# Folded four-layer linear chain with LoRA, quantised weights and top-two experts

A Trainium2 kernel in raw Bass, and a series of changes to it. Each change is traced through the code, then its result is given.

The kernel first folds the layers' weight matrices, each with the identity added and W1 quantised to a codebook with a LoRA delta, into one product held as a high and a low part in `h_hi` and `h_lo`. It then takes `x` in tiles of 128 rows, multiplies each tile by that product, adds LoRA terms chosen by label, and applies a top-two expert gate. The sync engine issues the loads and stores, the tensor engine multiplies into the PSUM buffers `acc` and `aux`, the scalar engine evacuates and makes high parts, the vector engine makes low parts, quantises and gates, and the Pool engine adds identities and copies the selected LoRA slices. Each engine runs its own program, and only semaphore counts order an access on one engine after an access on another. SBUF and PSUM buffers are reused in halves or slots, so every reuse depends on such a count.

## The kernel

This version passes the check below.

~~~python
from contextlib import ExitStack
from math import factorial
import concourse.bass as bass
from concourse import mybir
ALU = mybir.AluOpType
ACT = mybir.ActivationFunctionType
AX = mybir.AxisListType
F32 = mybir.dt.float32
F32R = mybir.dt.float32r
I32 = mybir.dt.int32
U32 = mybir.dt.uint32
P = 128
LOG2E = 1.4426950408889634
LN2_HIGH = 0.693359375
LN2_LOW = -2.12194440054690583e-4
ROUND = 1.5 * (1 << 23)
EXP_TERMS = 8
EXP_LOW, EXP_HIGH = -87.0, 88.0
BANK = 512
class Chain:
    def __init__(self, eng, sem):
        self.eng, self.sem, self.n = eng, sem, 0
    def __call__(self, instruction):
        instruction.then_inc(self.sem, 1)
        self.n = self.n + 1
        self.eng.wait_ge(self.sem, self.n)
def build(nc, x, lab0, codebook, lab2, lab7, W0, A0, B0, W1, scale_log, A1, B1, W2, A2, B2, W3, Wr, A3, B3, out):
    BATCH, SEQ, D = x.shape
    LABELS, _, R = A0.shape
    R1 = A1.shape[0]
    E, RE, _ = A3.shape
    ER = E * RE
    KT = D // P
    G1 = scale_log.shape[1]
    LEVELS = codebook.shape[0]
    TILES = BATCH * SEQ // P
    PER_BATCH = SEQ // P
    C_H, C_LOGIT, C_LOW2 = D, D + ER, D + ER + E
    C_ALL = C_LOW2 + LABELS * R
    NR = ER + E
    assert (D, PER_BATCH, D // G1, ER, KT, LEVELS, R1, R) == (1024, 2, P, P, 8, 8, 64, 32)
    W_IN = (C_LOW2, C_ALL, C_ALL)
    STEP0 = (0, KT + 1, 2 * KT + 1)
    PASSES = 3 * KT + 2
    HALF = KT // 2
    def chunks(width):
        return [(c, min(width, c + BANK)) for c in range(0, width, BANK)]
    with ExitStack() as ctx:
        def sb(name, shape, dt=F32, stack=ctx):
            return stack.enter_context(nc.sbuf_tensor(name, shape, dt))
        def sem(name):
            return ctx.enter_context(nc.semaphore(name))
        h_hi = sb("h_hi", [P, KT, C_ALL], F32R)
        h_lo = sb("h_lo", [P, KT, C_ALL], F32R)
        ident = sb("ident", [P, P])
        bp = sb("bp", [2 * R, C_ALL])
        b2raw, b0raw = sb("b2raw", [P, KT, R]), sb("b0raw", [P, KT, R])
        b2h, b2l = sb("b2h", [P, KT, R], F32R), sb("b2l", [P, KT, R], F32R)
        b0h, b0l = sb("b0h", [P, KT, R], F32R), sb("b0l", [P, KT, R], F32R)
        scale, rscale = sb("scale", [P, KT, G1]), sb("rscale", [P, KT, G1])
        exp_t, exp_n = sb("exp_t", [P, 2, KT, G1]), sb("exp_n", [P, KT, G1], I32)
        book = sb("book", [P, LEVELS])
        steps = sb("steps", [P, LEVELS])
        thr = sb("thr", [P, LEVELS])
        tmp8 = sb("tmp8", [P, 2 * LEVELS])
        labi = sb("labi", [1, 2 * BATCH], I32)
        labf = sb("labf", [1, 4 * BATCH])
        labu = sb("labu", [1, 2 * BATCH], I32)
        lab7i = sb("lab7i", [P, BATCH], I32)
        lab7f = sb("lab7f", [P, BATCH])
        iota_i = sb("iota_i", [P, E], I32)
        iota_f = sb("iota_f", [P, E])
        bias7 = sb("bias7", [P, BATCH, E])
        first = ExitStack()
        g = sb("g", [P, KT, C_ALL], F32, first)
        w1_st = sb("w1_st", [P, 2, KT, P], F32, first)
        w1_eff = sb("w1_eff", [P, HALF, KT, P], F32, first)
        ldelta = sb("ldelta", [P, KT, P], F32, first)
        qtmp = sb("qtmp", [P, KT, P], F32, first)
        a1 = sb("a1", [R1, D], F32, first)
        b1t = sb("b1t", [R1, D], F32, first)
        w_hi = sb("w_hi", [P, 2, KT, P], F32R, first)
        w_lo = sb("w_lo", [P, 2, KT, P], F32R, first)
        w_st = sb("w_st", [P, 2, KT, P], F32, first)
        first.close()
        second = ctx
        vb_hi, vb_lo = sb("vb_hi", [2 * R, C_LOW2], F32R), sb("vb_lo", [2 * R, C_LOW2], F32R)
        c_hi, c_lo = sb("c_hi", [R, LABELS * R], F32R), sb("c_lo", [R, LABELS * R], F32R)
        tsel_h, tsel_l = sb("tsel_h", [2 * R, 2, P], F32R), sb("tsel_l", [2 * R, 2, P], F32R)
        out_sb = sb("out_sb", [P, 2, D])
        v_sb = sb("v_sb", [P, P])
        vt_h, vt_l = sb("vt_h", [2 * R, P], F32R), sb("vt_l", [2 * R, P], F32R)
        vm_h, vm_l = sb("vm_h", [2 * R, P], F32R), sb("vm_l", [2 * R, P], F32R)
        hg = sb("hg", [P, E, RE])
        hgt_h, hgt_l = sb("hgt_h", [P, P], F32R), sb("hgt_l", [P, P], F32R)
        gate = sb("gate", [P, 96])
        top_i = sb("top_i", [P, 8], U32)
        used = 2 * C_LOW2 + 2 * LABELS * R + 4 * P + 2 * D + P + 4 * P + P + 2 * P + 96 + 8
        sb("pad", [P, KT * C_ALL - used])
        a0_raw = sb("a0_raw", [P, KT, LABELS * R])
        a0_hi, a0_lo = sb("a0_hi", [P, KT, LABELS * R], F32R), sb("a0_lo", [P, KT, LABELS * R], F32R)
        b3_raw = sb("b3_raw", [P, KT, E, RE])
        b3_hi, b3_lo = sb("b3_hi", [P, D], F32R), sb("b3_lo", [P, D], F32R)
        sel_hi, sel_lo = sb("sel_hi", [P, 2, KT, 2 * R], F32R), sb("sel_lo", [P, 2, KT, 2 * R], F32R)
        sb("pad2", [P, 10 * D - 3 * KT * LABELS * R - 3 * D - 4 * KT * 2 * R])
        xt_hi, xt_lo = sb("xt_hi", [P, 2, KT, P], F32R), sb("xt_lo", [P, 2, KT, P], F32R)
        x_st = sb("x_st", [P, 2, D])
        acc = ctx.enter_context(nc.psum_tensor("acc", [P, 2, 3 * BANK], F32))
        aux = ctx.enter_context(nc.psum_tensor("aux", [P, 2 * BANK], F32))
        V0 = D + NR
        w3_in = [sem(f"w3_in{k}") for k in range(KT)]
        small_in, bank_in, a3_in, a2_in = sem("small_in"), sem("book_in"), sem("a3_in"), sem("a2_in")
        w_in = [sem(f"w_in{i}") for i in range(2)]
        w1_in = [sem(f"w1_in{i}") for i in range(2)]
        a0_in, b3_in = sem("a0_in"), sem("b3_in")
        x_in = [sem(f"x_in{i}") for i in range(2)]
        out_done = [sem(f"out_done{i}") for i in range(2)]
        made = sem("made")
        w3_eye = sem("w3_eye")
        w3_t = sem("w3_t")
        split_hi = sem("split_hi")
        h_ready = sem("h_ready")
        h_used = sem("h_used")
        acc_done = sem("acc_done")
        acc_free = sem("acc_free")
        w_eye = sem("w_eye")
        w_hi_done = sem("w_hi_done")
        w_split = sem("w_split")
        b_hi, b_split = sem("b_hi"), sem("b_split")
        b1_t = sem("b1_t")
        tables = sem("tables")
        ld_done, aux_free = sem("ld_done"), sem("aux_free")
        v_ready, n_ready = sem("v_ready"), sem("n_ready")
        q_ready, q_sum, w1e_done = sem("q_ready"), sem("q_sum"), sem("w1e_done")
        dve_chain = sem("dve_chain")
        a0_hd, a0_done = sem("a0_hd"), sem("a0_done")
        b3_t, b3_hd, b3_done = sem("b3_t"), sem("b3_hd"), sem("b3_done")
        vb_hd, vb_done = sem("vb_hd"), sem("vb_done")
        zeroed = sem("zeroed")
        x_tr, x_hd, x_split = sem("x_tr"), sem("x_hd"), sem("x_split")
        sel_ready = sem("sel_ready")
        main_done = sem("main_done")
        v_out, v_tr, v_hd, v_split = sem("v_out"), sem("v_tr"), sem("v_hd"), sem("v_split")
        mix_done, m_hd, m_split = sem("mix_done"), sem("m_hd"), sem("m_split")
        logits_seen = sem("logits_seen")
        r_done, d_ready, e_ready = sem("r_done"), sem("d_ready"), sem("e_ready")
        hg_ready, g_tr, g_hd, g_split = sem("hg_ready"), sem("g_tr"), sem("g_hd"), sem("g_split")
        o_done, o_act, o_dve = sem("o_done"), sem("o_act"), sem("o_dve")
        GLINKS = 10
        SELS = 6
        x_rows = x.rearrange("b s d -> (b s) d")
        out_rows = out.rearrange("b s d -> (b s) d")
        def slices(w):
            return w.rearrange("(k p) i -> p k i", p=P)
        def wait_tile_used(eng, j, k):
            last = STEP0[j] + KT - 1 + (j != 1)
            if k < KT - 1:
                eng.wait_ge(h_used, (KT - 1) * last + k + 1)
            else:
                eng.wait_ge(acc_done, last + 1)
        def tile_schedule(eng, tile):
            tile(0, 0, 0, False, True)
            tile(1, 0, 1, True, True)
            with eng.Fori(1, BATCH - 1) as b:
                for h in range(2):
                    tile(b * 2 + h, b, h, True, True)
            tile(TILES - 2, BATCH - 1, 0, True, True)
            tile(TILES - 1, BATCH - 1, 1, True, False)
            tile(TILES, BATCH, 0, True, None)
        block = ctx.enter_context(nc.Block())
        @block.sync
        def _(sp):
            for h in range(2):
                sp.sem_inc(out_done[h], 16)
            for k in range(KT):
                sp.dma_start(g[:, :, k * P:(k + 1) * P], slices(W3)[:, :, k * P:(k + 1) * P]).then_inc(w3_in[k], 16)
                if k == 0:
                    sp.dma_start(w1_eff[:, 0].rearrange("p k i -> p (k i)"),
                                 A3.rearrange("e r d -> (e r) d")).then_inc(a3_in, 16)
                    sp.dma_start(w1_eff[0:E, 1].rearrange("p k i -> p (k i)"), Wr).then_inc(a3_in, 16)
            for u in range(2):
                sp.dma_start(w_st[:, u], slices(W2)[:, :, u * P:(u + 1) * P]).then_inc(w_in[u], 16)
            sp.dma_start(book[:], codebook.rearrange("(a c) -> a c", a=1).to_broadcast([P, LEVELS])).then_inc(bank_in, 16)
            sp.dma_start(scale[:], scale_log.rearrange("(k p) g a -> p k (g a)", p=P)).then_inc(bank_in, 16)
            sp.dma_start(w1_eff[:, 2, 0:HALF].rearrange("p k i -> p (k i)").rearrange("p (k r) -> p k r", r=R1),
                         B1.rearrange("(k p) r -> p k r", p=P)).then_inc(bank_in, 16)
            sp.dma_start(a1[:], A1).then_inc(bank_in, 16)
            for m in range(2):
                sp.dma_start(w1_st[:, m], slices(W1)[:, :, m * P:(m + 1) * P]).then_inc(w1_in[m], 16)
            sp.dma_start(labi[0:1, 0:BATCH], lab0.rearrange("(a c) -> a c", a=1)).then_inc(small_in, 16)
            sp.dma_start(labi[0:1, BATCH:], lab2.rearrange("(a c) -> a c", a=1)).then_inc(small_in, 16)
            sp.dma_start(lab7i[:], lab7.rearrange("(a c) -> a c", a=1).to_broadcast([P, BATCH])).then_inc(small_in, 16)
            sp.dma_start(b2raw[:], B2.rearrange("(k p) r -> p k r", p=P)).then_inc(small_in, 16)
            sp.dma_start(b0raw[:], B0.rearrange("(k p) r -> p k r", p=P)).then_inc(small_in, 16)
            for l in range(LABELS):
                sp.dma_start(g[:, :, C_LOW2 + l * R:C_LOW2 + (l + 1) * R],
                             A2[l].rearrange("(k p) r -> p k r", p=P)).then_inc(a2_in, 16)
            def load_w(W, i, h, cols, need):
                sp.wait_ge(w_split, need)
                sp.dma_start(w_st[:, h], slices(W)[:, :, cols]).then_inc(w_in[h], 16)
            def load_w1(h, cols, need):
                sp.wait_ge(q_ready, need)
                sp.dma_start(w1_st[:, h], slices(W1)[:, :, cols]).then_inc(w1_in[h], 16)
            for h in range(2):
                load_w(W2, 1, h, bass.ds((2 + h) * P, P), h + 1)
            with sp.Fori(0, HALF // 2) as i:
                for h in range(2):
                    m = i * 2 + h
                    load_w1(h, bass.ds(m * P + 2 * P, P), m + 1)
                    load_w(W2, i, h, bass.ds(m * P + 4 * P, P), m + 3)
            for h in range(2):
                load_w(W0, 0, h, bass.ds(h * P, P), KT - 1 + h)
            for h in range(2):
                load_w1(h, bass.ds((6 + h) * P, P), 5 + h)
            sp.wait_ge(w_split, 2 * KT)
            for l in range(LABELS):
                sp.dma_start(a0_raw[:, :, l * R:(l + 1) * R], A0[l].rearrange("(k p) r -> p k r", p=P)).then_inc(a0_in, 16)
            for e in range(E):
                sp.dma_start(b3_raw[:, :, e], B3[e].rearrange("(k p) r -> p k r", p=P)).then_inc(b3_in, 16)
            with sp.Fori(0, KT // 2 - 1) as i:
                for h in range(2):
                    m = i * 2 + h
                    load_w(W0, i, h, bass.ds(m * P + 2 * P, P), m + 2 * KT + 1)
            sp.wait_ge(w_split, 3 * KT)
            for t in range(2):
                sp.dma_start(x_st[:, t], x_rows[t * P:(t + 1) * P, :]).then_inc(x_in[t], 16)
            def tile_io(t, h, load, store):
                if load:
                    sp.wait_ge(x_tr, t * 2 + 2)
                    sp.dma_start(x_st[:, h], x_rows[bass.ds(t * P + 2 * P, P), :]).then_inc(x_in[h], 16)
                if store:
                    sp.wait_ge(o_act, t + 1)
                    sp.wait_ge(o_dve, t + 1)
                    sp.dma_start(out_rows[bass.ds(t * P, P), :], out_sb[:, h]).then_inc(out_done[h], 16)
            tile_io(0, 0, True, False)
            tile_io(1, 1, True, False)
            with sp.Fori(0, TILES // 2 - 2) as i:
                for h in range(2):
                    t = i * 2 + h
                    tile_io(t + 2, h, True, False)
                    tile_io(t, h, False, True)
            for t in range(TILES - 4, TILES):
                tile_io(t, t % 2, False, True)
            for h in range(2):
                sp.wait_ge(out_done[h], 16 * (TILES // 2 + 1))
        @block.gpsimd
        def _(pool):
            def add_eye(tile, m):
                return pool.tensor_tensor(tile[:, m, :], tile[:, m, :], ident[:], ALU.add)
            pool.sem_inc(q_sum, 1)
            pool.memset(ident[:], 0.0).then_inc(made, 1)
            pool.wait_ge(made, 1)
            pool.affine_select(out=ident[:], in_=ident[:], compare_op=ALU.not_equal, fill=1.0, base=0,
                               pattern=[[-1, P]], channel_multiplier=1).then_inc(made, 1)
            pool.iota(iota_i[:], pattern=[[1, E]], base=0, channel_multiplier=0).then_inc(made, 1)
            pool.wait_ge(made, 3)
            for k in range(KT):
                pool.wait_ge(w3_in[k], 16)
                add_eye(g[:, :, k * P:(k + 1) * P], k).then_inc(w3_eye, 1)
            def eye_w(h, m, load):
                pool.wait_ge(w_in[h], 16 * load)
                add_eye(w_st[:, h], m).then_inc(w_eye, 1)
            def quant_in(m, h, load, sl):
                pool.wait_ge(w1_in[h], 16 * load)
                pool.wait_ge(aux_free, m + 2)
                pool.tensor_tensor(w1_st[:, h], w1_st[:, h], ldelta[:], ALU.add).then_inc(v_ready, 1)
                pool.wait_ge(v_ready, m + 1)
                pool.wait_ge(tables, 1)
                pool.tensor_tensor(w1_st[:, h], w1_st[:, h], rscale[:, :, bass.ds(m, 1)].to_broadcast([P, KT, P]),
                                   ALU.mult).then_inc(n_ready, 1)
            def quant_out(m, slot):
                pool.wait_ge(q_ready, m + 1)
                pool.tensor_tensor(w1_eff[:, slot], w1_eff[:, slot], ldelta[:], ALU.add).then_inc(q_sum, 1)
                pool.wait_ge(q_sum, m + 2)
                add_eye(w1_eff[:, slot], m).then_inc(w1e_done, 1)
            for h in range(2):
                eye_w(h, h, 1)
            with pool.Fori(0, HALF // 2) as i:
                for h in range(2):
                    m = i * 2 + h
                    quant_in(m, h, i + 1, m)
                    eye_w(h, m + 2, i + 2)
                    quant_out(m, m)
            for m in range(HALF, KT):
                eye_w(m % 2, (m + 2) % KT, m // 2 + 2)
            with pool.Fori(0, HALF // 2) as i:
                for h in range(2):
                    m = i * 2 + h
                    quant_in(m + HALF, h, i + 1 + HALF // 2, m)
                    quant_out(m + HALF, m)
            for m in range(2, KT):
                eye_w(m % 2, m, KT // 2 + m // 2 + 1)
            pool.wait_ge(h_ready, 4 * KT)
            pool.memset(v_sb[:], 0.0).then_inc(zeroed, 1)
            pool.memset(tsel_h[:].bitcast(F32), 0.0).then_inc(zeroed, 1)
            pool.memset(tsel_l[:].bitcast(F32), 0.0).then_inc(zeroed, 1)
            pool.wait_ge(zeroed, 3)
            for s in range(2):
                pool.tensor_copy(tsel_h[:, s, 0:2 * R], ident[0:2 * R, 0:2 * R]).then_inc(zeroed, 1)
            pool.wait_ge(zeroed, 5)
            pool.wait_ge(a0_done, 1)
            pool.wait_ge(vb_done, 2)
            def select(t, b, h, first_use):
                l0 = pool.value_load(labu[0:1, bass.ds(b, 1)], min_val=0, max_val=LABELS - 1)
                l2 = pool.value_load(labu[0:1, bass.ds(b + BATCH, 1)], min_val=0, max_val=LABELS - 1)
                if not first_use:
                    pool.wait_ge(main_done, t - 1)
                    pool.wait_ge(mix_done, t - 1)
                for dst, src in ((tsel_h[0:R, h, R:2 * R], c_hi[:, bass.ds(l2 * R, R)]),
                                 (tsel_l[0:R, h, R:2 * R], c_lo[:, bass.ds(l2 * R, R)]),
                                 (sel_hi[:, h, :, 0:R], a0_hi[:, :, bass.ds(l0 * R, R)]),
                                 (sel_lo[:, h, :, 0:R], a0_lo[:, :, bass.ds(l0 * R, R)]),
                                 (sel_hi[:, h, :, R:2 * R], h_hi[:, :, bass.ds(l2 * R + C_LOW2, R)]),
                                 (sel_lo[:, h, :, R:2 * R], h_lo[:, :, bass.ds(l2 * R + C_LOW2, R)])):
                    pool.tensor_copy(dst, src).then_inc(sel_ready, 1)
            for h in range(2):
                select(h, 0, h, True)
            with pool.Fori(1, BATCH) as b:
                for h in range(2):
                    select(b * 2 + h, b, h, False)
        @block.scalar
        def _(act):
            act.sem_inc(acc_free, 2)
            act.wait_ge(small_in, 80)
            act.mul(b2h[:], b2raw[:], 0.5).then_inc(b_hi, 1)
            act.mul(b0h[:], b0raw[:], 0.5).then_inc(b_hi, 1)
            for k in range(KT):
                act.wait_ge(w3_t, k + 1)
                act.copy(h_hi[:, k, 0:C_LOW2], acc[:, k % 2, 0:C_LOW2]).then_inc(split_hi, 1)
            act.wait_ge(b1_t, 1)
            act.mul(b1t[:], aux[0:R1, :], 0.5).then_inc(aux_free, 1)
            def high(src, s, h, ready, count):
                act.wait_ge(ready, count)
                act.copy(w_hi[:, h], src).then_inc(w_hi_done, 1)
            def copy_delta(m):
                act.wait_ge(ld_done, m + 1)
                act.wait_ge(q_sum, m + 1)
                act.copy(ldelta[:], aux[:, :].rearrange("p (k i) -> p k i", k=KT)).then_inc(aux_free, 1)
            def evacuate(j, m, slot):
                act.copy(g[:, m, 0:W_IN[j]], acc[:, slot, 0:W_IN[j]]).then_inc(acc_free, 1)
            def turn(j):
                act.wait_ge(acc_free, 2 + STEP0[j] + KT)
                if j == 0:
                    act.wait_ge(a2_in, 16 * LABELS)
                for k in range(KT):
                    wait_tile_used(act, j, k)
                    act.copy(h_hi[:, k, :], g[:, k, :]).then_inc(split_hi, 1)
            high(w_st[:, 0], 0, 0, w_eye, 1)
            high(w_st[:, 1], 1, 1, w_eye, 2)
            def step(j, m, h, src, ready, count, delta=None):
                if delta is not None:
                    copy_delta(delta)
                act.wait_ge(acc_done, m + (STEP0[j] + 1))
                if src is not None:
                    high(src, None, h, ready, count)
                evacuate(j, m, (STEP0[j] + h) % 2)
            with act.Fori(0, HALF // 2) as i:
                for h in range(2):
                    m = i * 2 + h
                    step(0, m, h, w_st[:, h], w_eye, m + 3, delta=m)
            for m in (4, 5):
                step(0, m, m % 2, w_st[:, m % 2], w_eye, m + 3)
            for m in (6, 7):
                step(0, m, m % 2, w1_eff[:, m - 6], w1e_done, m - 5)
            turn(0)
            act.wait_ge(acc_done, KT + 1)
            act.copy(bp[R:2 * R, 0:C_LOW2], acc[0:R, 0, 0:C_LOW2]).then_inc(acc_free, 1)
            with act.Fori(0, HALF // 2) as i:
                for h in range(2):
                    m = i * 2 + h
                    step(1, m, h, w1_eff[:, i * (-2) + (2 + h)], w1e_done, m + 3, delta=m + HALF)
            for m in (4, 5):
                step(1, m, m % 2, w1_eff[:, m - 2], w1e_done, m + 3)
            for m in (6, 7):
                step(1, m, m % 2, w_st[:, m % 2], w_eye, KT + m - 5)
            turn(1)
            act.wait_ge(a0_in, 16 * LABELS)
            act.copy(a0_hi[:], a0_raw[:]).then_inc(a0_hd, 1)
            with act.Fori(0, KT // 2 - 1) as i:
                for h in range(2):
                    m = i * 2 + h
                    step(2, m, h, w_st[:, h], w_eye, m + (KT + 3))
            act.wait_ge(b3_t, 1)
            act.copy(b3_hi[:], aux[:, :]).then_inc(b3_hd, 1)
            for m in (6, 7):
                step(2, m, m % 2, None, None, None)
            def x_high(t, h, half):
                act.wait_ge(x_tr, t * 2 + (half + 1))
                act.copy(xt_hi[:, h, half * HALF:(half + 1) * HALF, :],
                         aux[:, 0:BANK].rearrange("p (k i) -> p k i", k=HALF)).then_inc(x_hd, 1)
            x_high(0, 0, 0)
            turn(2)
            act.wait_ge(acc_done, PASSES)
            act.copy(bp[0:R, :], acc[0:R, 1, 0:C_ALL]).then_inc(acc_free, 1)
            act.wait_ge(acc_free, 2 + PASSES)
            act.wait_ge(h_ready, 4 * KT)
            act.copy(c_hi[:], bp[0:R, C_LOW2:C_ALL]).then_inc(vb_hd, 1)
            act.copy(vb_hi[:], bp[:, 0:C_LOW2]).then_inc(vb_hd, 1)
            x_high(0, 0, 1)
            def tile(t, b, h, finish, ahead):
                if finish:
                    act.wait_ge(v_tr, t)
                    act.copy(vt_h[:], aux[0:2 * R, BANK:BANK + P]).then_inc(v_hd, 1)
                if ahead:
                    if finish:
                        act.wait_ge(main_done, t)
                    x_high(t + 1, 1 - h, 0)
                if finish:
                    act.wait_ge(mix_done, t)
                    act.copy(vm_h[:], aux[0:2 * R, BANK + P:BANK + 2 * P]).then_inc(m_hd, 1)
                    act.wait_ge(d_ready, t)
                    act.activation(gate[:, 24:25], gate[:, 25:26], ACT.Exp).then_inc(e_ready, 1)
                if ahead:
                    x_high(t + 1, 1 - h, 1)
                if finish:
                    act.wait_ge(g_tr, t)
                    act.copy(hgt_h[:], aux[:, BANK + 2 * P:BANK + 3 * P]).then_inc(g_hd, 1)
                    act.wait_ge(o_done, t)
                    act.wait_ge(out_done[1 - h], (b + h) * 16)
                    act.copy(out_sb[:, 1 - h, 0:BANK], acc[:, 1 - h, 0:BANK]).then_inc(o_act, 1)
            tile_schedule(act, tile)
        @block.vector
        def _(dve):
            link = Chain(dve, dve_chain)
            dve.wait_ge(bank_in, 64)
            link(dve.tensor_scalar(tmp8[:, 0:LEVELS], book[:], -1.0, None, ALU.mult))
            link(dve.tensor_tensor(tmp8[:, 0:LEVELS], tmp8[:, 0:LEVELS], book[:], ALU.max))
            link(dve.tensor_reduce(tmp8[:, 8:9], tmp8[:, 0:LEVELS], AX.X, ALU.max))
            link(dve.tensor_scalar(tmp8[:, 9:10], tmp8[:, 8:9], 1e-8, None, ALU.max))
            link(dve.reciprocal(tmp8[:, 10:11], tmp8[:, 9:10]))
            link(dve.tensor_scalar(book[:], book[:], tmp8[:, 10:11], None, ALU.mult))
            link(dve.tensor_tensor(thr[:, 0:7], book[:, 0:7], book[:, 1:8], ALU.add))
            link(dve.tensor_scalar(thr[:, 0:7], thr[:, 0:7], 0.5, None, ALU.mult))
            link(dve.tensor_tensor(steps[:, 0:7], book[:, 1:8], book[:, 0:7], ALU.subtract))
            def th(j):
                return thr[:, j:j + 1]
            link(dve.tensor_tensor(th(1), th(1), th(3), ALU.min))
            link(dve.tensor_tensor(th(5), th(5), th(3), ALU.max))
            link(dve.tensor_tensor(th(0), th(0), th(1), ALU.min))
            link(dve.tensor_tensor(th(6), th(6), th(5), ALU.max))
            link(dve.tensor_scalar(th(2), th(2), th(1), th(3), ALU.max, ALU.min))
            link(dve.tensor_scalar(th(4), th(4), th(3), th(5), ALU.max, ALU.min))
            xs, n_f, r_, p_ = scale[:], rscale[:], exp_t[:, 0], exp_t[:, 1]
            link(dve.tensor_scalar(xs, xs, EXP_LOW, EXP_HIGH, ALU.max, ALU.min))
            link(dve.tensor_scalar(n_f, xs, LOG2E, ROUND, ALU.mult, ALU.add))
            link(dve.tensor_scalar(n_f, n_f, ROUND, None, ALU.subtract))
            link(dve.scalar_tensor_tensor(out=r_, in0=n_f, scalar=-LN2_HIGH, in1=xs, op0=ALU.mult, op1=ALU.add))
            link(dve.scalar_tensor_tensor(out=r_, in0=n_f, scalar=-LN2_LOW, in1=r_, op0=ALU.mult, op1=ALU.add))
            link(dve.tensor_scalar(p_, r_, 1.0 / factorial(EXP_TERMS), None, ALU.mult))
            for d in range(EXP_TERMS - 1, 0, -1):
                link(dve.scalar_tensor_tensor(out=p_, in0=p_, scalar=1.0 / factorial(d), in1=r_,
                                              op0=ALU.add, op1=ALU.mult))
            link(dve.tensor_scalar(p_, p_, 1.0, None, ALU.add))
            link(dve.tensor_scalar(n_f, n_f, 127.0, float(1 << 23), ALU.add, ALU.mult))
            link(dve.tensor_copy(exp_n[:], n_f))
            link(dve.tensor_tensor(xs, p_, exp_n[:].bitcast(F32), ALU.mult))
            dve.reciprocal(rscale[:], xs).then_inc(tables, 1)
            dve.wait_ge(small_in, 80)
            nb = 2 * BATCH
            link(dve.tensor_copy(labf[:, 0:nb], labi[:]))
            link(dve.tensor_scalar(labf[:, nb:], labf[:, 0:nb], 0.0, float(LABELS), ALU.is_lt, ALU.mult))
            link(dve.tensor_tensor(labf[:, 0:nb], labf[:, 0:nb], labf[:, nb:], ALU.add))
            link(dve.tensor_scalar(labf[:, 0:nb], labf[:, 0:nb], 0.0, LABELS - 1.0, ALU.max, ALU.min))
            dve.tensor_copy(labu[:], labf[:, 0:nb]).then_inc(tables, 1)
            dve.wait_ge(made, 3)
            link(dve.tensor_copy(iota_f[:], iota_i[:]))
            link(dve.tensor_copy(lab7f[:], lab7i[:]))
            for b in range(BATCH):
                last = dve.tensor_scalar(bias7[:, b, :], iota_f[:], lab7f[:, b:b + 1], 5.0, ALU.is_equal, ALU.mult)
            link(last)
            for n, (raw, hi, lo) in enumerate(((b2raw, b2h, b2l), (b0raw, b0h, b0l))):
                dve.wait_ge(b_hi, n + 1)
                dve.scalar_tensor_tensor(out=lo[:], in0=raw[:], scalar=0.5, in1=hi[:].bitcast(F32),
                                         op0=ALU.mult, op1=ALU.subtract).then_inc(b_split, 1)
            for k in range(KT):
                dve.wait_ge(split_hi, k + 1)
                dve.tensor_tensor(h_lo[:, k, 0:C_LOW2], acc[:, k % 2, 0:C_LOW2], h_hi[:, k, 0:C_LOW2].bitcast(F32),
                                  ALU.subtract).then_inc(h_ready, 1)
            def low(src, h, count):
                dve.wait_ge(w_hi_done, count)
                dve.tensor_tensor(w_lo[:, h], src, w_hi[:, h].bitcast(F32), ALU.subtract).then_inc(w_split, 1)
            low(w_st[:, 0], 0, 1)
            low(w_st[:, 1], 1, 2)
            def quantise(m, h, slot):
                n = w1_st[:, h]
                q = w1_eff[:, slot]
                dve.wait_ge(n_ready, m + 1)
                link(dve.tensor_scalar(q, n, th(0), steps[:, 0:1], ALU.is_gt, ALU.mult))
                for j in range(1, LEVELS - 1):
                    link(dve.tensor_scalar(qtmp[:], n, th(j), steps[:, j:j + 1], ALU.is_gt, ALU.mult))
                    link(dve.tensor_tensor(q, q, qtmp[:], ALU.add))
                dve.scalar_tensor_tensor(out=q, in0=q, scalar=book[:, 0:1],
                                         in1=scale[:, :, bass.ds(m, 1)].to_broadcast([P, KT, P]),
                                         op0=ALU.add, op1=ALU.mult).then_inc(q_ready, 1)
            def step(j, m, h, src, count):
                dve.wait_ge(acc_done, m + (STEP0[j] + 1))
                low(src, h, count)
            def turn(j):
                for k in range(KT):
                    wait_tile_used(dve, j, k)
                    dve.wait_ge(split_hi, KT * (j + 1) + k + 1)
                    dve.tensor_tensor(h_lo[:, k, :], g[:, k, :], h_hi[:, k, :].bitcast(F32),
                                      ALU.subtract).then_inc(h_ready, 1)
            per = 2 * (1 + 2 * (LEVELS - 2))
            at = link.n
            with dve.Fori(0, HALF // 2) as i:
                link.n = i * per + at
                for h in range(2):
                    m = i * 2 + h
                    quantise(m, h, m)
                    step(0, m, h, w_st[:, h], m + 3)
            link.n = at + per * (HALF // 2)
            for m in (4, 5):
                step(0, m, m % 2, w_st[:, m % 2], m + 3)
            for m in (6, 7):
                step(0, m, m % 2, w1_eff[:, m - 6], m + 3)
            turn(0)
            at = link.n
            with dve.Fori(0, HALF // 2) as i:
                link.n = i * per + at
                for h in range(2):
                    m = i * 2 + h
                    dve.wait_ge(w_split, m + (KT + 1))
                    quantise(m + HALF, h, m)
                    step(1, m, h, w1_eff[:, i * (-2) + (2 + h)], m + (KT + 3))
            link.n = at + per * (HALF // 2)
            for m in (4, 5):
                step(1, m, m % 2, w1_eff[:, m - 2], m + KT + 3)
            for m in (6, 7):
                step(1, m, m % 2, w_st[:, m % 2], m + KT + 3)
            turn(1)
            dve.wait_ge(a0_hd, 1)
            dve.tensor_tensor(a0_lo[:], a0_raw[:], a0_hi[:].bitcast(F32), ALU.subtract).then_inc(a0_done, 1)
            with dve.Fori(0, KT // 2 - 1) as i:
                for h in range(2):
                    m = i * 2 + h
                    step(2, m, h, w_st[:, h], m + (2 * KT + 3))
            dve.wait_ge(b3_hd, 1)
            dve.tensor_tensor(b3_lo[:], aux[:, :], b3_hi[:].bitcast(F32), ALU.subtract).then_inc(b3_done, 1)
            def x_low(t, h, half):
                dve.wait_ge(x_hd, t * 2 + (half + 1))
                ks = slice(half * HALF, (half + 1) * HALF)
                dve.tensor_tensor(xt_lo[:, h, ks, :], aux[:, 0:BANK].rearrange("p (k i) -> p k i", k=HALF),
                                  xt_hi[:, h, ks, :].bitcast(F32), ALU.subtract).then_inc(x_split, 1)
            x_low(0, 0, 0)
            turn(2)
            dve.wait_ge(vb_hd, 2)
            dve.tensor_tensor(c_lo[:], bp[0:R, C_LOW2:C_ALL], c_hi[:].bitcast(F32), ALU.subtract).then_inc(vb_done, 1)
            dve.tensor_tensor(vb_lo[:], bp[:, 0:C_LOW2], vb_hi[:].bitcast(F32), ALU.subtract).then_inc(vb_done, 1)
            x_low(0, 0, 1)
            dve.wait_ge(zeroed, 3)
            def tile(t, b, h, finish, ahead):
                s = 1 - h
                if finish:
                    dve.wait_ge(main_done, t)
                    dve.tensor_copy(v_sb[:, 0:2 * R], acc[:, s, V0:V0 + 2 * R]).then_inc(v_out, 1)
                    dve.wait_ge(v_hd, t)
                    dve.tensor_tensor(vt_l[:], aux[0:2 * R, BANK:BANK + P], vt_h[:].bitcast(F32),
                                      ALU.subtract).then_inc(v_split, 1)
                if ahead:
                    x_low(t + 1, s, 0)
                if finish:
                    dve.wait_ge(m_hd, t)
                    dve.tensor_tensor(vm_l[:], aux[0:2 * R, BANK + P:BANK + 2 * P], vm_h[:].bitcast(F32),
                                      ALU.subtract).then_inc(m_split, 1)
                    lg, top, idx, g0, g1 = (gate[:, 8 * n:8 * n + 8] for n in (0, 1, 2, 4, 5))
                    link.n = t * GLINKS + (base - GLINKS)
                    dve.wait_ge(r_done, t)
                    link(dve.tensor_tensor(lg, acc[:, s, C_LOGIT:C_LOW2], bias7[:, b - 1 + h, :], ALU.add))
                    dve.sem_inc(logits_seen, 1)
                    link(dve.max(top, lg))
                    dve.tensor_tensor(gate[:, 25:26], gate[:, 9:10], gate[:, 8:9], ALU.subtract).then_inc(d_ready, 1)
                    link(dve.max_index(top_i[:], top, lg))
                    link(dve.tensor_copy(idx[:, 0:2], top_i[:, 0:2]))
                    dve.wait_ge(e_ready, t)
                    link(dve.tensor_scalar(gate[:, 26:27], gate[:, 24:25], 1.0, 0.5, ALU.add, ALU.mult))
                    link(dve.reciprocal(gate[:, 27:28], gate[:, 26:27]))
                    link(dve.tensor_scalar(gate[:, 28:29], gate[:, 27:28], gate[:, 24:25], None, ALU.mult))
                    link(dve.tensor_scalar(g0, iota_f[:], idx[:, 0:1], gate[:, 27:28], ALU.is_equal, ALU.mult))
                    link(dve.tensor_scalar(g1, iota_f[:], idx[:, 1:2], gate[:, 28:29], ALU.is_equal, ALU.mult))
                    link(dve.tensor_tensor(g0, g0, g1, ALU.add))
                    dve.tensor_tensor(hg[:], acc[:, s, C_H:C_LOGIT].rearrange("p (e r) -> p e r", e=E),
                                      g0.unsqueeze(2).to_broadcast([P, E, RE]), ALU.mult).then_inc(hg_ready, 1)
                if ahead:
                    x_low(t + 1, s, 1)
                if finish:
                    dve.wait_ge(g_hd, t)
                    dve.tensor_tensor(hgt_l[:], aux[:, BANK + 2 * P:BANK + 3 * P], hgt_h[:].bitcast(F32),
                                      ALU.subtract).then_inc(g_split, 1)
                    dve.wait_ge(o_done, t)
                    dve.wait_ge(out_done[s], (b + h) * 16)
                    dve.tensor_copy(out_sb[:, s, BANK:D], acc[:, s, BANK:D]).then_inc(o_dve, 1)
            base = link.n
            tile_schedule(dve, tile)
        @block.tensor
        def _(pe):
            def turn_tile(dst, src, **kw):
                return pe.transpose(dst, src, ident[0:src.shape[0], 0:src.shape[0]])
            pe.wait_ge(made, 2)
            pe.wait_ge(a3_in, 32)
            for k in range(KT):
                pe.wait_ge(w3_eye, k + 1)
                if k >= 2:
                    pe.wait_ge(h_ready, k - 1)
                for n in range(KT):
                    turn_tile(acc[:, k % 2, n * P:(n + 1) * P], g[:, n, k * P:(k + 1) * P])
                turn_tile(acc[:, k % 2, C_H:C_LOGIT], w1_eff[:, 0, k, :])
                turn_tile(acc[:, k % 2, C_LOGIT:C_LOW2], w1_eff[0:E, 1, k, :]).then_inc(w3_t, 1)
            pe.wait_ge(bank_in, 64)
            b1 = w1_eff[:, 2, 0:HALF].rearrange("p k i -> p (k i)").rearrange("p (k r) -> p k r", r=R1)
            for k in range(KT):
                last = turn_tile(aux[0:R1, k * P:(k + 1) * P], b1[:, k, :])
            last.then_inc(b1_t, 1)
            def delta(m):
                pe.wait_ge(aux_free, m + 1)
                for k in range(KT):
                    last = pe.matmul(aux[:, k * P:(k + 1) * P], b1t[:, k * P:(k + 1) * P],
                                     a1[:, bass.ds(m * P, P)], start=True, stop=True)
                last.then_inc(ld_done, 1)
            def one_pass(j, slot, w_h, w_l, rows):
                width = W_IN[j]
                for k in range(KT):
                    pe.wait_ge(h_ready, KT * j + k + 1)
                    for n, (a, b) in enumerate(((w_h, h_hi), (w_h, h_lo), (w_l, h_hi))):
                        for c0, c1 in chunks(width):
                            last = pe.matmul(acc[0:rows, slot, c0:c1], a[:, k, :], b[:, k, c0:c1],
                                             start=(k == 0 and n == 0), stop=(k == KT - 1 and n == 2))
                    last.then_inc(h_used if k < KT - 1 else acc_done, 1)
            def step(j, m, h):
                pe.wait_ge(w_split, m + (KT * j + 1))
                pe.wait_ge(acc_free, m + (STEP0[j] + 1))
                one_pass(j, (STEP0[j] + h) % 2, w_hi[:, h], w_lo[:, h], P)
            pe.wait_ge(h_ready, KT)
            for j in range(2):
                with pe.Fori(0, HALF // 2) as i:
                    for h in range(2):
                        m = i * 2 + h
                        delta(m + j * HALF)
                        step(j, m, h)
                with pe.Fori(HALF // 2, KT // 2) as i:
                    for h in range(2):
                        step(j, i * 2 + h, h)
                if j == 0:
                    pe.wait_ge(b_split, 2)
                    pe.wait_ge(acc_free, KT + 1)
                    one_pass(0, 0, b2h, b2l, R)
            with pe.Fori(0, KT // 2 - 1) as i:
                for h in range(2):
                    step(2, i * 2 + h, h)
            pe.wait_ge(b3_in, 16 * E)
            pe.wait_ge(aux_free, KT + 1)
            for k in range(KT):
                last = turn_tile(aux[:, k * P:(k + 1) * P], b3_raw[:, k].rearrange("p e r -> p (e r)"))
            last.then_inc(b3_t, 1)
            for m in (6, 7):
                step(2, m, m % 2)
            def x_turn(t, h, half, load):
                pe.wait_ge(x_in[h], 16 * load)
                if not isinstance(t, int) or t or half:
                    pe.wait_ge(x_split, t * 2 + half)
                for k in range(HALF):
                    kk = half * HALF + k
                    last = turn_tile(aux[:, k * P:(k + 1) * P], x_st[:, h, kk * P:(kk + 1) * P])
                last.then_inc(x_tr, 1)
            pe.wait_ge(b3_done, 1)
            x_turn(0, 0, 0, 1)
            pe.wait_ge(acc_free, PASSES)
            one_pass(2, 1, b0h, b0l, R)
            x_turn(0, 0, 1, 1)
            pe.wait_ge(h_ready, 4 * KT)
            def three(dst, a, b, start=False, stop=False, **kw):
                (ah, al), (bh, bl) = a, b
                for n, (p, q) in enumerate(((ah, bh), (ah, bl), (al, bh))):
                    last = pe.matmul(dst, p, q, start=start and n == 0, stop=stop and n == 2, skip_group_check=True)
                return last
            def tile(t, b, h, finish, ahead):
                s = 1 - h
                def big(k):
                    for n, (a, b) in enumerate(((xt_hi, h_hi), (xt_hi, h_lo), (xt_lo, h_hi))):
                        for c0, c1 in chunks(D):
                            pe.matmul(acc[:, h, c0:c1], a[:, h, k, :], b[:, k, c0:c1],
                                      start=(k == 0 and n == 0), stop=False, skip_group_check=True)
                def small(k):
                    for n, (a, b, c) in enumerate(((xt_hi, h_hi, sel_hi), (xt_hi, h_lo, sel_lo), (xt_lo, h_hi, sel_hi))):
                        pe.matmul(acc[:, h, C_H:C_LOW2], a[:, h, k, :], b[:, k, C_H:C_LOW2],
                                  start=(k == 0 and n == 0), stop=False, skip_group_check=True)
                        last = pe.matmul(acc[:, h, V0:V0 + 2 * R], a[:, h, k, :], c[:, h, k, :],
                                         start=False, stop=(k == KT - 1 and n == 2), skip_group_check=True)
                    return last
                if ahead is not None:
                    pe.wait_ge(x_split, t * 2 + 2)
                    if finish:
                        if not isinstance(t, int) or t >= 2:
                            pe.wait_ge(o_act, t - 1)
                            pe.wait_ge(o_dve, t - 1)
                            pe.wait_ge(hg_ready, t - 1)
                for k in range(KT):
                    if ahead is not None:
                        big(k)
                        if finish:
                            if k == 0:
                                pe.wait_ge(sel_ready, t * SELS + SELS)
                            last = small(k)
                    if finish and k == 0:
                        pe.wait_ge(v_out, t)
                        turn_tile(aux[:, BANK:BANK + P], v_sb[:]).then_inc(v_tr, 1)
                    if ahead and k == 1:
                        x_turn(t + 1, s, 0, b + 1 + h)
                    if finish and k == 2:
                        pe.wait_ge(v_split, t)
                        three(aux[:, BANK + P:BANK + 2 * P], (tsel_h[:, s], tsel_l[:, s]), (vt_h[:], vt_l[:]),
                              True, True).then_inc(mix_done, 1)
                    if finish and k == 3:
                        pe.wait_ge(m_split, t)
                        three(acc[:, s, C_H:C_LOW2], (vm_h[:], vm_l[:]),
                              (vb_hi[:, C_H:C_LOW2], vb_lo[:, C_H:C_LOW2]), stop=True).then_inc(r_done, 1)
                        for c0, c1 in chunks(D):
                            three(acc[:, s, c0:c1], (vm_h[:], vm_l[:]), (vb_hi[:, c0:c1], vb_lo[:, c0:c1]))
                    if ahead and k == 4:
                        x_turn(t + 1, s, 1, b + 1 + h)
                    if finish and k == 5:
                        pe.wait_ge(hg_ready, t)
                        turn_tile(aux[:, BANK + 2 * P:BANK + 3 * P],
                                  hg[:].rearrange("p e r -> p (e r)")).then_inc(g_tr, 1)
                    if finish and k == 6:
                        pe.wait_ge(g_split, t)
                        for c0, c1 in chunks(D):
                            done = three(acc[:, s, c0:c1], (hgt_h[:], hgt_l[:]), (b3_hi[:, c0:c1], b3_lo[:, c0:c1]),
                                         stop=True)
                        done.then_inc(o_done, 1)
                if ahead is not None:
                    if not finish:
                        pe.wait_ge(sel_ready, SELS)
                        for k in range(KT):
                            last = small(k)
                    last.then_inc(main_done, 1)
            tile_schedule(pe, tile)
    return nc
_INS = ['x', 'itok_B_0_4', 'condB_codebook', 'itok_B_0_2', 'itok_B_0_7', 'L0_cond_weight', 'L0_cond_lora_A',
        'L0_cond_lora_B_w', 'L1_cond_weight', 'L1_cond_scale_log', 'L1_cond_lora_A', 'L1_cond_lora_B',
        'L2_cond_W', 'L2_cond_lora_A', 'L2_cond_lora_B_w', 'L3_cond_W', 'L3_cond_Wr', 'L3_cond_A', 'L3_cond_B']
def kernel(**inputs):
    import numpy as _np
    import concourse.bacc as _bacc
    from concourse import mybir as _mybir
    from concourse.bass_utils import run_bass_kernel_spmd as _run
    nc = _bacc.Bacc("TRN2", target_bir_lowering=False, num_devices=1)
    arrays, args = {}, []
    for name in _INS:
        a = _np.ascontiguousarray(inputs[name])
        arrays[f"in_{name}_dram"] = a
        args.append(nc.dram_tensor(f"in_{name}_dram", a.shape, _mybir.dt.from_np(a.dtype), kind="ExternalInput").ap())
    shape = inputs['x'].shape
    args.append(nc.dram_tensor("out_0_dram", shape, _mybir.dt.float32, kind="ExternalOutput").ap())
    build(nc, *args)
    r = _run(nc, [arrays], core_ids=[0])
    return r.results[0]["out_0_dram"]
~~~

## The check

Each version is built for the chip and then run in the instruction-level simulator with its race detector on. The run must end, and the outputs must be finite and agree with the reference within bounds. A version can fail by a data race (a PSUM bank conflict among them), a semaphore race, a deadlock, NaN or inf, wrong values, a read of memory that it has not written, or a refusal by the build. The simulator fills memory that was never written with NaN and refuses most reads of bytes that still belong to an earlier tile.

## Change 1, to the kernel above

~~~diff
--- before.py
+++ after.py
@@ -271,7 +271,7 @@
             def quant_out(m, slot):
                 pool.wait_ge(q_ready, m + 1)
                 pool.tensor_tensor(w1_eff[:, slot], w1_eff[:, slot], ldelta[:], ALU.add).then_inc(q_sum, 1)
-                pool.wait_ge(q_sum, m + 2)
+                pool.wait_ge(q_sum, m + 1)
                 add_eye(w1_eff[:, slot], m).then_inc(w1e_done, 1)
             for h in range(2):
                 eye_w(h, h, 1)
~~~

The change lowers the threshold of the Pool engine's wait on `q_sum` in `quant_out`, between the `ldelta` add and `add_eye`, from `m + 2` to `m + 1`. Two things are to be checked: whether `add_eye` starts only after the add into `w1_eff[:, slot]` has completed, and whether `copy_delta` still overwrites `ldelta` only after that add has read it.

`pool.sem_inc(q_sum, 1)` at the head of the Pool program puts `q_sum` at 1, and each `quant_out` adds 1 when its `ldelta` add completes. Before the add of call `m` the count is `m + 1`; that add raises it to `m + 2`. At `m = 0` the new wait asks for 1, which the `sem_inc` alone supplies. The wait on `q_ready` stands ahead of the add. So no line holds `add_eye(w1_eff[:, slot], m)` until the add has written the block that it reads.

The Trainium skill's page "GPSIMD Engine Reference" states that completion does not hold back the next Pool instruction. The stale reads it reports cross cores, while here each core reads its own partitions, so the certain breach is of the race detector's rule.

`copy_delta(m)` waits for `q_sum` at `m + 1`, the initial 1 plus the adds of calls 0 to `m - 1`. `ldelta` is therefore overwritten only after its last reader, and that place holds. The unordered read of `w1_eff` remains a data race.

Verdict: it fails with a data race.

Result: the version failed with a data race.

~~~text
RaceCondition: Single-core race (core 0)
READ(w1_eff) without proper synchronization with prior op WRITE(w1_eff) which is Pool instruction #22, but this READ is only synchronized with Pool instructions through #20.
Prior Instruction I-334 :  PL TensorTensor out=[dt.float32@w1_eff_set:R[Pool_tmp_339][[4096, 128], [1, 1024]]] in=[dt.float32@w1_eff_set:R[Pool_tmp_339][[4096, 128], [1, 1024]], dt.float32@ldelta_set:[[1024, 128], [1, 1024]]] op=AluOpType.add  update:S[q_sum]++1
Current Instruction I-342 :  PL TensorTensor out=[dt.float32@w1_eff_set:R[Pool_tmp_349][[4096, 128], [1, 128]]] in=[dt.float32@w1_eff_set:R[Pool_tmp_349][[4096, 128], [1, 128]], dt.float32@ident_set:[[128, 128], [1, 128]]] op=AluOpType.add  update:S[w1e_done]++1
~~~

## Change 2, to the kernel above

~~~diff
--- before.py
+++ after.py
@@ -127,9 +127,9 @@
         w_hi_done = sem("w_hi_done")
         w_split = sem("w_split")
         b_hi, b_split = sem("b_hi"), sem("b_split")
-        b1_t = sem("b1_t")
+        b1_t, b1_done = sem("b1_t"), sem("b1_done")
         tables = sem("tables")
-        ld_done, aux_free = sem("ld_done"), sem("aux_free")
+        ld_done, ld_copied = sem("ld_done"), sem("ld_copied")
         v_ready, n_ready = sem("v_ready"), sem("n_ready")
         q_ready, q_sum, w1e_done = sem("q_ready"), sem("q_sum"), sem("w1e_done")
         dve_chain = sem("dve_chain")
@@ -170,8 +170,6 @@
         block = ctx.enter_context(nc.Block())
         @block.sync
         def _(sp):
-            for h in range(2):
-                sp.sem_inc(out_done[h], 16)
             for k in range(KT):
                 sp.dma_start(g[:, :, k * P:(k + 1) * P], slices(W3)[:, :, k * P:(k + 1) * P]).then_inc(w3_in[k], 16)
                 if k == 0:
@@ -242,12 +240,11 @@
             for t in range(TILES - 4, TILES):
                 tile_io(t, t % 2, False, True)
             for h in range(2):
-                sp.wait_ge(out_done[h], 16 * (TILES // 2 + 1))
+                sp.wait_ge(out_done[h], 16 * (TILES // 2))
         @block.gpsimd
         def _(pool):
             def add_eye(tile, m):
                 return pool.tensor_tensor(tile[:, m, :], tile[:, m, :], ident[:], ALU.add)
-            pool.sem_inc(q_sum, 1)
             pool.memset(ident[:], 0.0).then_inc(made, 1)
             pool.wait_ge(made, 1)
             pool.affine_select(out=ident[:], in_=ident[:], compare_op=ALU.not_equal, fill=1.0, base=0,
@@ -262,7 +259,7 @@
                 add_eye(w_st[:, h], m).then_inc(w_eye, 1)
             def quant_in(m, h, load, sl):
                 pool.wait_ge(w1_in[h], 16 * load)
-                pool.wait_ge(aux_free, m + 2)
+                pool.wait_ge(ld_copied, m + 1)
                 pool.tensor_tensor(w1_st[:, h], w1_st[:, h], ldelta[:], ALU.add).then_inc(v_ready, 1)
                 pool.wait_ge(v_ready, m + 1)
                 pool.wait_ge(tables, 1)
@@ -271,7 +268,7 @@
             def quant_out(m, slot):
                 pool.wait_ge(q_ready, m + 1)
                 pool.tensor_tensor(w1_eff[:, slot], w1_eff[:, slot], ldelta[:], ALU.add).then_inc(q_sum, 1)
-                pool.wait_ge(q_sum, m + 2)
+                pool.wait_ge(q_sum, m + 1)
                 add_eye(w1_eff[:, slot], m).then_inc(w1e_done, 1)
             for h in range(2):
                 eye_w(h, h, 1)
@@ -328,14 +325,14 @@
                 act.wait_ge(w3_t, k + 1)
                 act.copy(h_hi[:, k, 0:C_LOW2], acc[:, k % 2, 0:C_LOW2]).then_inc(split_hi, 1)
             act.wait_ge(b1_t, 1)
-            act.mul(b1t[:], aux[0:R1, :], 0.5).then_inc(aux_free, 1)
+            act.mul(b1t[:], aux[0:R1, :], 0.5).then_inc(b1_done, 1)
             def high(src, s, h, ready, count):
                 act.wait_ge(ready, count)
                 act.copy(w_hi[:, h], src).then_inc(w_hi_done, 1)
             def copy_delta(m):
                 act.wait_ge(ld_done, m + 1)
-                act.wait_ge(q_sum, m + 1)
-                act.copy(ldelta[:], aux[:, :].rearrange("p (k i) -> p k i", k=KT)).then_inc(aux_free, 1)
+                act.wait_ge(w1e_done, m)
+                act.copy(ldelta[:], aux[:, :].rearrange("p (k i) -> p k i", k=KT)).then_inc(ld_copied, 1)
             def evacuate(j, m, slot):
                 act.copy(g[:, m, 0:W_IN[j]], acc[:, slot, 0:W_IN[j]]).then_inc(acc_free, 1)
             def turn(j):
@@ -416,7 +413,8 @@
                     act.wait_ge(g_tr, t)
                     act.copy(hgt_h[:], aux[:, BANK + 2 * P:BANK + 3 * P]).then_inc(g_hd, 1)
                     act.wait_ge(o_done, t)
-                    act.wait_ge(out_done[1 - h], (b + h) * 16)
+                    if not isinstance(t, int) or t >= 3:
+                        act.wait_ge(out_done[1 - h], (b - 1 + h) * 16)
                     act.copy(out_sb[:, 1 - h, 0:BANK], acc[:, 1 - h, 0:BANK]).then_inc(o_act, 1)
             tile_schedule(act, tile)
         @block.vector
@@ -588,7 +586,8 @@
                     dve.tensor_tensor(hgt_l[:], aux[:, BANK + 2 * P:BANK + 3 * P], hgt_h[:].bitcast(F32),
                                       ALU.subtract).then_inc(g_split, 1)
                     dve.wait_ge(o_done, t)
-                    dve.wait_ge(out_done[s], (b + h) * 16)
+                    if not isinstance(t, int) or t >= 3:
+                        dve.wait_ge(out_done[s], (b - 1 + h) * 16)
                     dve.tensor_copy(out_sb[:, s, BANK:D], acc[:, s, BANK:D]).then_inc(o_dve, 1)
             base = link.n
             tile_schedule(dve, tile)
@@ -611,8 +610,9 @@
             for k in range(KT):
                 last = turn_tile(aux[0:R1, k * P:(k + 1) * P], b1[:, k, :])
             last.then_inc(b1_t, 1)
+            pe.wait_ge(b1_done, 1)
             def delta(m):
-                pe.wait_ge(aux_free, m + 1)
+                pe.wait_ge(ld_copied, m)
                 for k in range(KT):
                     last = pe.matmul(aux[:, k * P:(k + 1) * P], b1t[:, k * P:(k + 1) * P],
                                      a1[:, bass.ds(m * P, P)], start=True, stop=True)
@@ -648,7 +648,7 @@
                 for h in range(2):
                     step(2, i * 2 + h, h)
             pe.wait_ge(b3_in, 16 * E)
-            pe.wait_ge(aux_free, KT + 1)
+            pe.wait_ge(ld_copied, KT)
             for k in range(KT):
                 last = turn_tile(aux[:, k * P:(k + 1) * P], b3_raw[:, k].rearrange("p e r -> p (e r)"))
             last.then_inc(b3_t, 1)
~~~

The change removes the initial increments of `out_done` and `q_sum`, splits `aux_free` into `b1_done` and `ld_copied`, makes `copy_delta` wait on `w1e_done`, and renumbers the affected waits. Two things are to be checked: whether each `out_done` threshold equals 16 times the stores that must have left that half of `out_sb`, and whether `ld_copied` and `w1e_done` order every reuse of `aux` and `ldelta`.

Call `t = 2 * b + h` of `tile` writes tile `t - 1` into half `1 - h`. The earlier tiles in that half are `t - 3`, `t - 5` and so on, which makes `b - 1 + h` stores of 16 each. The threshold `(b - 1 + h) * 16` is that number, now that `out_done` starts at 0. Calls 1 and 2 are the first writes of their halves and need none: call 1 omits the wait, and in the loop call 2 asks for 0. Each half stores `TILES // 2` tiles, and 16 times that is the closing threshold.

The tensor engine waits for `b1_done` before `delta(0)` overwrites the `aux` data that `b1t` is made from. `delta(m)` waits for `ld_copied` at `m`, so copies 0 to `m - 1` have read `aux`; the `b3_raw` transposes wait for all `KT`.

`copy_delta(m)` waits for `w1e_done` at `m`. Count `m` comes from the `add_eye` of call `m - 1`, behind the wait for `q_sum` at `m`; `q_sum` starts from 0, so the add of call `m - 1` has read `ldelta`. `add_eye` needs nothing further, so no circle forms.

Verdict: it passes the check.

Result: the version passed the check.

## Change 3, on top of change 2

~~~diff
--- before.py
+++ after.py
@@ -268,7 +268,7 @@
             def quant_out(m, slot):
                 pool.wait_ge(q_ready, m + 1)
                 pool.tensor_tensor(w1_eff[:, slot], w1_eff[:, slot], ldelta[:], ALU.add).then_inc(q_sum, 1)
-                pool.wait_ge(q_sum, m + 1)
+                pool.wait_ge(q_sum, m + 2)
                 add_eye(w1_eff[:, slot], m).then_inc(w1e_done, 1)
             for h in range(2):
                 eye_w(h, h, 1)
~~~

The change raises the threshold of the Pool engine's wait on `q_sum` in `quant_out` from `m + 1` to `m + 2`. Two things are to be checked: whether `q_sum` can reach `m + 2` by increments that do not themselves depend on this wait, and whether `w1e_done` reaches the counts for which `copy_delta` and `step` wait on the scalar engine.

`q_sum` has no initial increment in the version it starts from. Its only source is the `ldelta` add in `quant_out`, one per call. After the add of call `m` the count is `m + 1`, and the next increment belongs to call `m + 1`, which the same Pool program reaches only after this wait. At `m = 0` the count is 1 and the wait asks for 2. The Pool engine waits for an instruction of its own that lies behind the wait.

`add_eye` of call 0 is thus never issued and `w1e_done` stays at 0. On the scalar engine `copy_delta(0)` passes, since it asks for 0, but `copy_delta(1)` asks for 1 and stops. The later `step` calls that wait on `w1e_done` are not reached.

The rest follows. `ld_copied` stays at 1 and the tensor engine stops in `delta(2)`, which asks for 2. `n_ready` stays at 1 and the vector engine stops in `quantise(1)`. `q_ready` stays at 1 and the sync engine stops in the `load_w1` that needs 2. Every engine is parked: a deadlock.

Verdict: it deadlocks.

Result: the version deadlocked.

~~~text
DeadlockException: Deadlock detected!
simulate(): machine quiescent with 6 timeline(s) still parked — deadlock:
  Core 0: PL waits for an instruction of its own.
  The program has branches, so an instruction said to be still to come may never run.
  Core 0: PL is stuck at I-4323 (FusedRegOps, just before kernel.py:247): q_sum (Sem143) is 1 and must be >= 2. PL I-331 (TensorTensor, kernel.py:270) adds 1 on each pass of its loop, and PL is stuck in that loop at I-4323; 3 more instructions would add to it.
  Core 0: PE is stuck at I-4397 (FusedRegOps, just before kernel.py:617): ld_copied (Sem139) is 1 and must be >= 2. ACT I-755 (TensorCopy, kernel.py:335) adds 1 on each pass of its loop, and ACT is stuck in that loop at I-772; 3 more instructions would add to it.
[cut]
~~~

## Change 4, to the kernel above

~~~diff
--- before.py
+++ after.py
@@ -588,7 +588,8 @@
                     dve.tensor_tensor(hgt_l[:], aux[:, BANK + 2 * P:BANK + 3 * P], hgt_h[:].bitcast(F32),
                                       ALU.subtract).then_inc(g_split, 1)
                     dve.wait_ge(o_done, t)
-                    dve.wait_ge(out_done[s], (b + h) * 16)
+                    if not isinstance(t, int) or t >= 3:
+                        dve.wait_ge(out_done[s], (b - 1 + h) * 16)
                     dve.tensor_copy(out_sb[:, s, BANK:D], acc[:, s, BANK:D]).then_inc(o_dve, 1)
             base = link.n
             tile_schedule(dve, tile)
~~~

The change replaces the vector engine's wait on `out_done[s]` for `(b + h) * 16` by one for `(b - 1 + h) * 16`, omitted where `t` is an integer below 3. Two things are to be checked: whether the new threshold, with the sync engine's `sem_inc` counted, covers the previous store from `out_sb[:, s]`, and whether the tile that omits the wait writes a half with no store outstanding.

The sync engine's `sp.sem_inc(out_done[h], 16)` is still there, so each `out_done` semaphore starts at 16 and the first store of a half brings it to 32. Tile 0 is stored from half 0. The vector engine next writes that half in call `t = 3`, with `b = 1`, `h = 1` and `s = 0`. Its threshold is now `(1 - 1 + 1) * 16`, or 16, which the `sem_inc` alone meets; covering the store takes 32.

No other line fills the gap. The scalar engine still waits for `(b + h) * 16`, but within the call that wait precedes only its own copy into columns `0:BANK`. The `g_hd` count that the vector engine awaits is raised before that scalar wait, and `o_done` comes from matmuls.

Call 1 omits the wait and writes half 0 for the first time, so no store is outstanding there. Call 2, in the loop, asks for 0 and writes half 1 for the first time. That place holds, but in call 3 `dve.tensor_copy(out_sb[:, s, BANK:D], ...)` may write while the store of tile 0 reads the same columns: a data race.

Verdict: it fails with a data race.

Result: the version failed with a data race.

~~~text
RaceCondition: Single-core race (core 0)
WRITE(out_sb) without proper synchronization with prior op READ(out_sb) that updates out_done0 to 32, but this WRITE only waited on out_done0 >= 16. The prior op is SDMA packets on HWDGE queue of SP (qSPDynamicHW) engines 0,1,2,3,4,5,6,7,8,9,10,11,12,13,14,15 (#66 on engine 0).
Prior Instruction I-224 :  SP DMACopy out=[dt.float32@out_0_dram_set:R[SP_tmp_222][[1024, 128], [1, 1024]], R64[SP_bcreg1_lo:SP_bcreg1_hi]] in=[dt.float32@out_sb_set:[[2048, 128], [1, 1024]], R64[SP_bcreg1_lo:SP_bcreg1_hi]] queue=qSPDynamicHW mode=Copy oob_is_err=True cce_op=AluOpType.bypass single_packet=False ant_dge_precooked=True  update:S[out_done0]+=16
[cut]
~~~

## Change 5, on top of change 2

This one passes the check and is taken as given; a later change starts from it.

~~~diff
--- before.py
+++ after.py
@@ -1,5 +1,4 @@
 from contextlib import ExitStack
-from math import factorial
 import concourse.bass as bass
 from concourse import mybir
 ALU = mybir.AluOpType
@@ -10,12 +9,6 @@
 I32 = mybir.dt.int32
 U32 = mybir.dt.uint32
 P = 128
-LOG2E = 1.4426950408889634
-LN2_HIGH = 0.693359375
-LN2_LOW = -2.12194440054690583e-4
-ROUND = 1.5 * (1 << 23)
-EXP_TERMS = 8
-EXP_LOW, EXP_HIGH = -87.0, 88.0
 BANK = 512
 class Chain:
     def __init__(self, eng, sem):
@@ -58,7 +51,6 @@
         b2h, b2l = sb("b2h", [P, KT, R], F32R), sb("b2l", [P, KT, R], F32R)
         b0h, b0l = sb("b0h", [P, KT, R], F32R), sb("b0l", [P, KT, R], F32R)
         scale, rscale = sb("scale", [P, KT, G1]), sb("rscale", [P, KT, G1])
-        exp_t, exp_n = sb("exp_t", [P, 2, KT, G1]), sb("exp_n", [P, KT, G1], I32)
         book = sb("book", [P, LEVELS])
         steps = sb("steps", [P, LEVELS])
         thr = sb("thr", [P, LEVELS])
@@ -128,7 +120,7 @@
         w_split = sem("w_split")
         b_hi, b_split = sem("b_hi"), sem("b_split")
         b1_t, b1_done = sem("b1_t"), sem("b1_done")
-        tables = sem("tables")
+        exp_done, tables = sem("exp_done"), sem("tables")
         ld_done, ld_copied = sem("ld_done"), sem("ld_copied")
         v_ready, n_ready = sem("v_ready"), sem("n_ready")
         q_ready, q_sum, w1e_done = sem("q_ready"), sem("q_sum"), sem("w1e_done")
@@ -142,7 +134,6 @@
         main_done = sem("main_done")
         v_out, v_tr, v_hd, v_split = sem("v_out"), sem("v_tr"), sem("v_hd"), sem("v_split")
         mix_done, m_hd, m_split = sem("mix_done"), sem("m_hd"), sem("m_split")
-        logits_seen = sem("logits_seen")
         r_done, d_ready, e_ready = sem("r_done"), sem("d_ready"), sem("e_ready")
         hg_ready, g_tr, g_hd, g_split = sem("hg_ready"), sem("g_tr"), sem("g_hd"), sem("g_split")
         o_done, o_act, o_dve = sem("o_done"), sem("o_act"), sem("o_dve")
@@ -318,6 +309,8 @@
         @block.scalar
         def _(act):
             act.sem_inc(acc_free, 2)
+            act.wait_ge(bank_in, 64)
+            act.activation(scale[:], scale[:], ACT.Exp).then_inc(exp_done, 1)
             act.wait_ge(small_in, 80)
             act.mul(b2h[:], b2raw[:], 0.5).then_inc(b_hi, 1)
             act.mul(b0h[:], b0raw[:], 0.5).then_inc(b_hi, 1)
@@ -438,21 +431,8 @@
             link(dve.tensor_tensor(th(6), th(6), th(5), ALU.max))
             link(dve.tensor_scalar(th(2), th(2), th(1), th(3), ALU.max, ALU.min))
             link(dve.tensor_scalar(th(4), th(4), th(3), th(5), ALU.max, ALU.min))
-            xs, n_f, r_, p_ = scale[:], rscale[:], exp_t[:, 0], exp_t[:, 1]
-            link(dve.tensor_scalar(xs, xs, EXP_LOW, EXP_HIGH, ALU.max, ALU.min))
-            link(dve.tensor_scalar(n_f, xs, LOG2E, ROUND, ALU.mult, ALU.add))
-            link(dve.tensor_scalar(n_f, n_f, ROUND, None, ALU.subtract))
-            link(dve.scalar_tensor_tensor(out=r_, in0=n_f, scalar=-LN2_HIGH, in1=xs, op0=ALU.mult, op1=ALU.add))
-            link(dve.scalar_tensor_tensor(out=r_, in0=n_f, scalar=-LN2_LOW, in1=r_, op0=ALU.mult, op1=ALU.add))
-            link(dve.tensor_scalar(p_, r_, 1.0 / factorial(EXP_TERMS), None, ALU.mult))
-            for d in range(EXP_TERMS - 1, 0, -1):
-                link(dve.scalar_tensor_tensor(out=p_, in0=p_, scalar=1.0 / factorial(d), in1=r_,
-                                              op0=ALU.add, op1=ALU.mult))
-            link(dve.tensor_scalar(p_, p_, 1.0, None, ALU.add))
-            link(dve.tensor_scalar(n_f, n_f, 127.0, float(1 << 23), ALU.add, ALU.mult))
-            link(dve.tensor_copy(exp_n[:], n_f))
-            link(dve.tensor_tensor(xs, p_, exp_n[:].bitcast(F32), ALU.mult))
-            dve.reciprocal(rscale[:], xs).then_inc(tables, 1)
+            dve.wait_ge(exp_done, 1)
+            dve.reciprocal(rscale[:], scale[:]).then_inc(tables, 1)
             dve.wait_ge(small_in, 80)
             nb = 2 * BATCH
             link(dve.tensor_copy(labf[:, 0:nb], labi[:]))
@@ -564,8 +544,8 @@
                     lg, top, idx, g0, g1 = (gate[:, 8 * n:8 * n + 8] for n in (0, 1, 2, 4, 5))
                     link.n = t * GLINKS + (base - GLINKS)
                     dve.wait_ge(r_done, t)
-                    link(dve.tensor_tensor(lg, acc[:, s, C_LOGIT:C_LOW2], bias7[:, b - 1 + h, :], ALU.add))
-                    dve.sem_inc(logits_seen, 1)
+                    link(dve.tensor_tensor(lg, acc[:, s, C_LOGIT:C_LOW2],
+                                           bias7[:, b - 1 + h, :], ALU.add))
                     link(dve.max(top, lg))
                     dve.tensor_tensor(gate[:, 25:26], gate[:, 9:10], gate[:, 8:9], ALU.subtract).then_inc(d_ready, 1)
                     link(dve.max_index(top_i[:], top, lg))
~~~

## Change 6, on top of change 5

~~~diff
--- before.py
+++ after.py
@@ -498,7 +498,6 @@
                 link.n = i * per + at
                 for h in range(2):
                     m = i * 2 + h
-                    dve.wait_ge(w_split, m + (KT + 1))
                     quantise(m + HALF, h, m)
                     step(1, m, h, w1_eff[:, i * (-2) + (2 + h)], m + (KT + 3))
             link.n = at + per * (HALF // 2)
@@ -546,6 +545,7 @@
                     dve.wait_ge(r_done, t)
                     link(dve.tensor_tensor(lg, acc[:, s, C_LOGIT:C_LOW2],
                                            bias7[:, b - 1 + h, :], ALU.add))
+                    dve.wait_ge(tables, 2)
                     link(dve.max(top, lg))
                     dve.tensor_tensor(gate[:, 25:26], gate[:, 9:10], gate[:, 8:9], ALU.subtract).then_inc(d_ready, 1)
                     link(dve.max_index(top_i[:], top, lg))
~~~

The change removes the vector engine's wait on `w_split` ahead of `quantise` in the second quantising loop, and adds a wait for `tables` at 2 before `dve.max` in `tile`. Two things are to be checked: whether the reads of a `w1_eff` slot by `high` and `low` are ordered before `quantise` overwrites it, and whether `tables` reaches 2 independently of the added wait.

`w_split` counts completed `low` calls: two before the first loop, then one for each of the eight `step(0, ...)` calls. `step(0, 6, ...)` reads `w1_eff[:, 0]`, and its `low` is the ninth. The first `quantise` of the second loop, with `m = 0`, overwrites that slot. The scalar engine's `high` read is covered, because that `low` waited for `w_hi_done` at 9. The removed wait asked for `w_split` at 9 and covered the `low` read.

No other wait ahead of that write reaches nine. The waits of `turn(0)` rest on passes whose highest `w_split` demand is 8. `n_ready` rests on `delta(4)`, which the tensor engine issues before `step(1, 0, ...)` asks for 9. The write to `w1_eff` is thus unordered after the read: a data race. The breach is of the detector's rule; nine vector instructions lie between, and the Trainium skill's page "VectorE: DVE Perf Modes" finds one enough to remove even a same-engine read-after-write hazard.

`tables` gets both increments before `tile_schedule(dve, tile)`, so the added wait is met.

Verdict: it fails with a data race.

Result: the version failed with a data race.

~~~text
RaceCondition: Single-core race (core 0)
WRITE(w1_eff) without proper synchronization with prior op READ(w1_eff) which is DVE instruction #106, but this WRITE is only synchronized with DVE instructions through #105.
Prior Instruction I-1361 : DVE TensorTensor wait:S[w_hi_done]>=9 out=[dt.float32r@w_lo_set:[[2048, 128], [1, 1024]]] in=[dt.float32@w1_eff_set:[[4096, 128], [1, 1024]], dt.float32@w_hi_set:[[2048, 128], [1, 1024]]] op=AluOpType.subtract  update:S[w_split]++1
[cut]
~~~

## Change 7, on top of change 2

~~~diff
--- before.py
+++ after.py
@@ -240,11 +240,12 @@
             for t in range(TILES - 4, TILES):
                 tile_io(t, t % 2, False, True)
             for h in range(2):
-                sp.wait_ge(out_done[h], 16 * (TILES // 2))
+                sp.wait_ge(out_done[h], 16 * (TILES // 2 + 1))
         @block.gpsimd
         def _(pool):
             def add_eye(tile, m):
                 return pool.tensor_tensor(tile[:, m, :], tile[:, m, :], ident[:], ALU.add)
+            pool.sem_inc(q_sum, 1)
             pool.memset(ident[:], 0.0).then_inc(made, 1)
             pool.wait_ge(made, 1)
             pool.affine_select(out=ident[:], in_=ident[:], compare_op=ALU.not_equal, fill=1.0, base=0,
~~~

The change raises the sync engine's closing `out_done` thresholds to `16 * (TILES // 2 + 1)` and adds an initial Pool `sem_inc` of 1 on `q_sum`. Two things are to be checked: whether the increments made on each `out_done` semaphore add up to the closing threshold, and whether the wait on `q_sum` for `m + 1` in `quant_out` holds `add_eye` until the add into `w1_eff` completes.

In the version it starts from, `out_done` has no initial increment. Each half stores `TILES // 2` tiles, one per store of 16, so each semaphore ends at `16 * (TILES // 2)`. The closing waits now ask for 16 more, which nothing supplies. The sync engine would stop there for good; this fault lies at the end of its program.

`q_sum` now starts at 1 through `pool.sem_inc(q_sum, 1)`, while `quant_out` still waits for `m + 1`. Before the add of call `m` the count is 1 plus `m` earlier adds, which already equals `m + 1`. At `m = 0` the wait asks for 1 and passes on the `sem_inc` alone, with the add into `w1_eff[:, slot]` possibly still running. `add_eye` then reads block `m` of that slot. A later place in the Pool program is not a wait for completion, which the detector requires, and the preceding wait on `q_ready` stands before the add.

This happens in the first pass of the first quantising loop, long before any output store, so the data race on `w1_eff` is met ahead of the closing waits.

Verdict: it fails with a data race.

Result: the version failed with a data race.

~~~text
RaceCondition: Single-core race (core 0)
READ(w1_eff) without proper synchronization with prior op WRITE(w1_eff) which is Pool instruction #22, but this READ is only synchronized with Pool instructions through #20.
Prior Instruction I-332 :  PL TensorTensor out=[dt.float32@w1_eff_set:R[Pool_tmp_337][[4096, 128], [1, 1024]]] in=[dt.float32@w1_eff_set:R[Pool_tmp_337][[4096, 128], [1, 1024]], dt.float32@ldelta_set:[[1024, 128], [1, 1024]]] op=AluOpType.add  update:S[q_sum]++1
Current Instruction I-340 :  PL TensorTensor out=[dt.float32@w1_eff_set:R[Pool_tmp_347][[4096, 128], [1, 128]]] in=[dt.float32@w1_eff_set:R[Pool_tmp_347][[4096, 128], [1, 128]], dt.float32@ident_set:[[128, 128], [1, 128]]] op=AluOpType.add  update:S[w1e_done]++1
~~~
